# A change to a kernel

A Trainium2 kernel in Tile. Each change is traced through the code before it is run; then its result is given, and at the end why.

## The inputs

The reference program's inputs, by name, type and shape:

~~~text
L0_attn_hidden_states: float32 [2, 1024, 512]
L0_attn_Wq: float32 [512, 1024]
L0_attn_Wk: float32 [512, 1024]
L0_attn_Wv: float32 [512, 2048]
L0_attn_Wg: float32 [512, 2048]
L0_attn_Ws: float32 [512, 1024]
L0_attn_Wo: float32 [2048, 512]
L0_attn_g_norm_weight: float32 [128]
L0_ffn_w_router: float32 [2, 512]
L0_ffn_w_fc: float32 [2, 2048, 512]
L0_ffn_w_proj: float32 [2, 512, 2048]
~~~

## The kernel

This version passes the check below. Parts that the changes do not touch are left out, as marked.

~~~python
from contextlib import ExitStack
import concourse.bass as bass
import concourse.tile as tile
from concourse.ap import dram_disjoint_views
from concourse import mybir
from concourse.bass import ts
from concourse.masks import make_identity
from concourse._compat import with_exitstack
F32 = mybir.dt.float32
AF = mybir.ActivationFunctionType
ALU = mybir.AluOpType
AX = mybir.AxisListType
P = 128
B, T, D = 2, 1024, 512
NT = B * T // P
NBLK = B * T // 512
DC = D // P
NE, HID = 2, 2048
HQ = 512
NHQ = HID // HQ
H, DK, DV, M = 16, 64, 128, 64
HG = 4
NG = H // HG
NPR = HG // 2
NC = T // P
EPS = 1e-5
NSLOT = 17 * P
# ... lines 28 to 35 stand in the diff
    ctx: ExitStack,
    tc: tile.TileContext,
    x_in: bass.AP,
    w_fc: bass.AP,
    w_proj: bass.AP,
    w_router: bass.AP,
    w_q: bass.AP,
    w_ks: bass.AP,
    w_v: bass.AP,
    w_g: bass.AP,
    w_o: bass.AP,
    g_norm: bass.AP,
    out: bass.AP,
):
    nc = tc.nc
    PSUM = bass.MemoryType.PSUM
    const = ctx.enter_context(tc.tile_pool(name="const", bufs=1))
    large = ctx.enter_context(tc.tile_pool(name="large", bufs=14))
    wpool = ctx.enter_context(tc.tile_pool(name="wq", bufs=2))
    work = ctx.enter_context(tc.tile_pool(name="work", bufs=2))
    small = ctx.enter_context(tc.tile_pool(name="small", bufs=3))
    ps2 = ctx.enter_context(tc.tile_pool(name="ps2", bufs=2, space=PSUM))
    ps1 = ctx.enter_context(tc.tile_pool(name="ps1", bufs=1, space=PSUM))
    def token_rows(ph):
        return [large_tile([P, 4, ROW], f"x{ph}_{blk}") for blk in range(NBLK)]
    def large_tile(shape, name):
# ... lines 62 to 73 stand in the diff
    nc.gpsimd.memset(ones, 1.0)
    causal = const.tile([P, NPR, P], F32, tag="causal", name="causal")
    for h in range(NPR):
        nc.gpsimd.affine_select(
            out=causal[:, h, :],
            in_=ones,
            pattern=[[1, P]],
            compare_op=ALU.is_ge,
            fill=0.0,
            base=0,
            channel_multiplier=-1,
# ... lines 85 to 90 stand in the diff
    nc.vector.tensor_tensor(
        wd, wrow[:, :, :, 0].rearrange("p q c -> p c q"),
        wrow[:, :, :, 1].rearrange("p q c -> p c q"), ALU.subtract,
    )
    wd = wd.rearrange("p c q -> p (c q)")
    toki = const.tile([P, NT], mybir.dt.int32, tag="toki", name="toki")
    nc.gpsimd.iota(toki, pattern=[[P, NT]], base=0, channel_multiplier=1)
    tokid = const.tile([P, NT], F32, tag="tokid", name="tokid")
    nc.gpsimd.tensor_copy(tokid, toki)
    tili = const.tile([P, NT], mybir.dt.int32, tag="tili", name="tili")
# ... lines 101 to 113 stand in the diff
    gn = const.tile([P, 1], F32, tag="gn", name="gn")
    nc.sync.dma_start(out=gn, in_=g_norm)
    gnh = const.tile([P, 1], F32, tag="gnh", name="gnh")
    nc.vector.tensor_scalar(gnh, gn, 0.5, None, ALU.mult)
    sk_st, sv_st = [], []
    for b in range(B):
        sk = const.tile([P, NPR, 2 * M], F32, tag=f"sk{b}", name=f"sk{b}")
        sv = const.tile([P, NPR, 2 * DV], F32, tag=f"sv{b}", name=f"sv{b}")
        nc.gpsimd.memset(sk, 0.0)
# ... lines 123 to 128 stand in the diff
    x1_views = dram_disjoint_views(x1, NSLOT // P)
    out_views = dram_disjoint_views(out.rearrange("n p d -> (n p) d"), NSLOT // P)
    def load_w(src, name):
# ... lines 132 to 155 stand in the diff
        return small.tile(shape, dt, tag=tag, name=name, bufs=bufs)
    def load_expert(src, e, ck, name):
        t = large_tile([P, src.shape[2]], name)
        nc.sync.dma_start(
            out=t, in_=src[bass.ds(e * NHQ + ck, 1), :, :].rearrange("o p f -> p (o f)")
# ... lines 161 to 169 stand in the diff
            self.before = small_t([P, NT], "bef", f"bef{ph}")
            self.pos = small_t([P, NT], "pos", f"pos{ph}", mybir.dt.int32)
            self.own = small_t([P, NPASS], "own", f"own{ph}")
            self.seen = self.ranked = self.done = 0
        def feed(self):
            V, i = nc.vector, self.seen
            nm = f"{self.ph}_{i}"
            row = self.rows[i // 4][:, i % 4, :]
            st = small.tile([P, 6], F32, tag="bnst", name=f"bnst{nm}")
            V.bn_stats(st, row[:, 0:D])
            V.bn_aggr(row[:, D : D + 2], st)
            prod = work.tile([P, D], F32, tag="prod", name=f"pr{nm}", bufs=1)
            V.scalar_tensor_tensor(
                prod, row[:, 0:D], row[:, D : D + 1], wd, ALU.subtract, ALU.mult,
                accum_out=row[:, D + 2 : D + 3],
            )
            self.seen += 1
# ... lines 187 to 196 stand in the diff
            g = slice(i0, i0 + n)
            rows = self.rows[i0 // 4][:, i0 % 4 : i0 % 4 + n, :]
            nm = f"{ph}_{i0}"
            V.tensor_scalar(e1[:, g].unsqueeze(2), rows[:, :, D + 2 : D + 3], 0.0, None, ALU.is_lt)
            V.tensor_tensor_scan(
                run[:, g], ones[:, 0:n], e1[:, g],
                run[:, i0 - 1 : i0] if i0 else 0.0, ALU.mult, ALU.add,
            )
            V.tensor_tensor(before[:, g], run[:, g], e1[:, g], ALU.subtract)
# ... lines 206 to 213 stand in the diff
            V.tensor_tensor(self.pos[:, g], r0, r1, ALU.add)
            rstd = rows[:, :, D + 1 : D + 2]
            nc.scalar.activation(rstd, rstd, AF.Sqrt, bias=eps)
            V.reciprocal(rstd, rstd)
            for i in range(i0, i0 + n):
                nc.gpsimd.indirect_dma_start(
                    out=xs_views[i][:, :],
                    out_offset=bass.IndirectOffsetOnAxis(ap=self.pos[:, i : i + 1], axis=0),
                    in_=rows[:, i - i0, :],
# ... lines 223 to 246 stand in the diff
            nc.sync.dma_start(
                out=raw,
                in_=xs[bass.ds(self.first[ps], n * P), :].rearrange("(j p) f -> p j f", p=P),
            )
# ... lines 251 to 258 stand in the diff
            k = small_t([P, 1], "k", f"k{ph}")
# ... lines 260 to 270 stand in the diff
            V.tensor_scalar(f0, own[:, 0:1], float(self.passes[0] * P), None, ALU.mult)
            for j in range(1, NPASS):
                start = float(self.starts[j] * P + REGION)
                V.tensor_scalar(f1, f0, -1.0, start, ALU.mult, ALU.add)
                V.scalar_tensor_tensor(f[:, j : j + 1], f0, 2.0, own[:, j : j + 1], ALU.mult, ALU.mult)
                V.scalar_tensor_tensor(
                    f[:, j : j + 1], own[:, j : j + 1], -start, f[:, j : j + 1], ALU.mult, ALU.add
                )
                V.tensor_tensor(f[:, j : j + 1], f[:, j : j + 1], f1, ALU.add)
                if j < NPASS - 1:
                    V.scalar_tensor_tensor(
                        f0, own[:, j : j + 1], float(self.passes[j] * P), f0, ALU.mult, ALU.add
                    )
            V.tensor_scalar(tab[:, 2 : 2 + NPASS], own, -1.0, 1.0, ALU.mult, ALU.add)
            V.tensor_copy(tab[:, 3 + NPASS :], f[:, 1:])
            ld = nc.sync.value_load
            for e in range(NE):
                end = ld(tab[0:1, e : e + 1], min_val=e * REGION, max_val=e * REGION + NT * P)
                for t in range(1 + e):
                    nc.sync.dma_start(
                        out=xs_views[NT + e][bass.ds(end + t * P, P), :], in_=blank
                    )
            for j in range(1, NPASS):
                self.first.append(ld(
                    tab[0:1, 2 + NPASS + j : 3 + NPASS + j],
# ... lines 296 to 305 stand in the diff
            nc.vector.tensor_tensor(
                d.unsqueeze(2), raw[:, :, D + 1 : D + 2], raw[:, :, D + 2 : D + 3], ALU.mult
            )
            nc.vector.scalar_tensor_tensor(mw, d, -1.0, d, ALU.mult, ALU.min)
# ... lines 310 to 315 stand in the diff
                nc.vector.tensor_scalar(
                    xn, raw[:, j, 0:D], raw[:, j, D : D + 1], raw[:, j, D + 1 : D + 2],
                    ALU.subtract, ALU.mult,
                )
                tp = ps1.tile([P, DC, P], F32, tag="tr", name=f"lt{ph}_{ps}_{j}")
# ... lines 321 to 327 stand in the diff
            nc.scalar.activation(r, h, AF.Relu, scale=0.5)
            t = work.tile([P, n], F32, tag="sq", name=f"t{nm}")
            nc.vector.scalar_tensor_tensor(t, h, 0.5, r, ALU.mult, ALU.add)
            at = work.tile([P, n], F32, tag=A_TAGS[hc], name=f"a{nm}", bufs=3)
            nc.scalar.activation(at, t, AF.Square)
            return at
        def hidden(ps, ck, xT, wfc, a):
            n = PASSES[ps] * P
            for hc in range(HQ // P):
                nm = f"{ph}_{ps}_{ck}_{hc}"
                hp = ps2.tile([P, n], F32, tag="pj", name=f"hp{nm}")
                for dc in range(DC):
                    nc.tensor.matmul(
                        hp,
                        lhsT=wfc[:, dc * HQ + hc * P : dc * HQ + (hc + 1) * P],
                        rhs=xT[:, dc, :],
                        start=(dc == 0), stop=(dc == DC - 1),
                    )
                a.append(activate(hp, hc, nm))
                yield
        def token_sums(ps, xT):
            lo, hi = slice(0, 256), slice(256, 512)
            T = large_tile([P, 4, 2, 256], f"T{ph}_{ps}")
            V = nc.vector
            V.tensor_tensor(T[:, 0], xT[:, 0:2, hi], xT[:, 0:2, lo], ALU.subtract)
            V.tensor_tensor(T[:, 1], xT[:, 2:4, hi], T[:, 0], ALU.subtract)
            V.tensor_tensor(T[:, 2], xT[:, 2:4, hi], xT[:, 0:2, hi], ALU.subtract)
            V.tensor_tensor(T[:, 3], xT[:, 2:4, lo], T[:, 1], ALU.subtract)
            return T
        def weight_sums(ps, ck, wfc):
            w = wfc.rearrange("p (k d h) -> p k d h", k=2, d=2)
            lo, hi = slice(0, 256), slice(256, 512)
            S = large_tile([P, 4, 2, 256], f"S{ph}_{ps}_{ck}")
            G = nc.gpsimd
            G.tensor_tensor(S[:, 0], w[:, 0, :, hi], w[:, 1, :, hi], ALU.add)
            G.tensor_tensor(S[:, 1], S[:, 0], w[:, 0, :, lo], ALU.subtract)
            G.tensor_tensor(S[:, 2], w[:, 0, :, lo], w[:, 0, :, hi], ALU.subtract)
            G.tensor_tensor(S[:, 3], w[:, 1, :, lo], S[:, 1], ALU.subtract)
            return S
        def hidden_fast(ps, ck, xT, T, wfc, S, a):
            w = wfc.rearrange("p (k d h) -> p k d h", k=2, d=2)
            lo, hi = slice(0, 256), slice(256, 512)
            a += [None] * 4
            for q in range(2):
                nm = f"{ph}_{ps}_{ck}_{q}"
                first, second = ts(q, P), slice(256 + q * P, 256 + (q + 1) * P)
                U = ps2.tile([P, 256], F32, tag="pj", name=f"hU{nm}")
                V = ps2.tile([P, 256], F32, tag="pj", name=f"hV{nm}")
                C = ps1.tile([P, 256], F32, tag="st", name=f"hC{nm}")
                def product(bank, left, right, start):
                    for d in range(2):
                        nc.tensor.matmul(
                            bank, lhsT=left[:, d, :], rhs=right[:, d, :],
                            start=start and d == 0, stop=d == 1, skip_group_check=True,
                        )
                def keep(name):
                    t = work.tile([P, 256], F32, tag=name, name=f"{name}{nm}")
                    nc.scalar.copy(t, U)
                    return t
                hA = work.tile([P, 512], F32, tag="oT", name=f"hA{nm}")
                hB = work.tile([P, 512], F32, tag="oT", name=f"hB{nm}")
                product(U, w[:, 0, :, first], xT[:, 0:2, lo], True)
                p1 = keep("rC")
                product(V, S[:, 0, :, first], T[:, 0], True)
                product(C, w[:, 1, :, first], xT[:, 2:4, lo], True)
                nc.vector.tensor_tensor(hA[:, lo], C, p1, ALU.add)
                yield
                product(U, S[:, 1, :, first], T[:, 1], False)
                u2 = keep("e")
                yield
                product(U, S[:, 2, :, first], T[:, 2], False)
                u3 = keep("uT")
                nc.vector.tensor_tensor(hB[:, hi], V, u3, ALU.add)
                yield
                product(U, w[:, 1, :, second], T[:, 3], False)
                nc.scalar.copy(hB[:, lo], U)
                a[q + 2] = activate(hB, q + 2, nm + "b")
                yield
                product(V, S[:, 3, :, first], xT[:, 2:4, hi], False)
                nc.vector.tensor_tensor(hA[:, hi], V, u2, ALU.add)
                a[q] = activate(hA, q, nm + "a")
        def project(ps, ck, a, wp, ops, raw, mw):
            for j in range(PASSES[ps]):
                if ck == 0:
                    pool, tag = OP_TAGS[j]
                    ops.append(pool.tile([P, D], F32, tag=tag, name=f"op{ph}_{ps}_{j}"))
                for hc in range(HQ // P):
                    nc.tensor.matmul(
                        ops[j], lhsT=a[hc][:, ts(j, P)], rhs=wp[:, ts(hc, D)],
                        start=(ck == 0 and hc == 0), stop=(ck == NHQ - 1 and hc == HQ // P - 1),
                    )
                    yield
                if ck == NHQ - 1:
                    y = raw[:, j, 0:D]
                    nc.vector.scalar_tensor_tensor(
# ... lines 423 to 434 stand in the diff
        for ps in range(NPASS):
# ... lines 436 to 489 stand in the diff
                nc.tensor.matmul(
                    pj, lhsT=xT[u.blk][:, dc, ts(u.c % 4, P)], rhs=w[:, ts(dc, 512)],
                    start=(dc == 0), stop=(dc == DC - 1),
                )
            return pj
        def keys_slots(u):
            pj = project_tokens(u, u.wks, "pks")
            u.k = work.tile([P, HG * DK], F32, tag="k", name=f"k{u.nm}")
            nc.scalar.copy(u.k, pj[:, 0 : HG * DK])
            u.E = work.tile([P, HG * M], F32, tag="E", name=f"E{u.nm}", bufs=3)
            nc.vector.tensor_scalar(u.E, pj[:, HG * DK :], -32.0, 32.0, ALU.max, ALU.min)
            nc.scalar.activation(u.E, u.E, AF.Exp)
        def values(u):
            pj = project_tokens(u, u.wv, "pv")
            u.v = work.tile([P, HG * DV], F32, tag="v", name=f"v{u.nm}", bufs=3)
            nc.scalar.copy(u.v, pj)
        def gates(u):
            pj = project_tokens(u, u.wg, "pg")
            th = work.tile([P, HG * DV], F32, tag="th", name=f"th{u.nm}")
            nc.scalar.activation(th, pj, AF.Tanh, scale=0.5)
            u.sg = work.tile([P, HG * DV], F32, tag="sg", name=f"sg{u.nm}", bufs=3)
            nc.vector.scalar_tensor_tensor(u.sg, th, 1.0, pj, ALU.add, ALU.mult)
        def queries(u, prev):
            if u.c % 4:
                u.qT = prev.qT
                return
            u.qT = work.tile([P, NPR, 512], F32, tag="qT", name=f"qT{u.nm}")
            for pr in range(NPR):
                pj = ps2.tile([P, 512], F32, tag="pj", name=f"pq{u.nm}_{pr}")
                for dc in range(DC):
                    c0 = dc * HG * DK + pr * P
                    nc.tensor.matmul(
                        pj, lhsT=u.wq[:, c0 : c0 + P], rhs=xT[u.blk][:, dc, :],
                        start=(dc == 0), stop=(dc == DC - 1),
                    )
                nc.scalar.mul(u.qT[:, pr, :], pj, DK ** -0.5)
        def transpose_keys_slots(u):
            tp = ps1.tile([P, 2 * NPR, P], F32, tag="tr", name=f"tk{u.nm}")
# ... lines 528 to 532 left out
        def masked_products(u, name, lT, rT):
            m = work.tile([P, HG, P], F32, tag="msk", name=f"{name}{u.nm}", bufs=3)
            for j in range(2):
                r = slice(j * 64, (j + 1) * 64)
                pp = ps2.tile([P, NPR, P], F32, tag="at", name=f"{name}p{u.nm}_{j}")
# ... lines 538 to 558 left out
            op = ps1.tile([P, NPR, P], F32, tag="ok", name=f"ok{u.nm}")
# ... lines 560 to 573 left out
        def slot_softmax(u):
            tp = ps1.tile([P, HG, M], F32, tag="st", name=f"ts{u.nm}")
# ... lines 576 to 587 left out
        def update_key_state(u):
            if u.c == NC - 1:
                return
            sp = ps1.tile([P, NPR, 2 * M], F32, tag="st", name=f"skp{u.nm}")
# ... lines 592 to 596 left out
            for j in range(2):
                r, m = slice(j * DK, (j + 1) * DK), ts(j, M)
                st = sk_st[u.b][r, :, m]
# ... lines 600 to 603 left out
        def transpose_u(u):
            tp = ps1.tile([P, NPR, P], F32, tag="tr", name=f"tu{u.nm}")
# ... lines 606 to 609 left out
            u.uT = work.tile([P, NPR, P], F32, tag="uT", name=f"uT{u.nm}")
# ... lines 611 to 613 left out
        def outputs(u):
# ... lines 615 to 627 left out
            sq = work.tile([P, HG, DV], F32, tag="sq", name=f"sq{u.nm}")
            nc.scalar.activation(sq, op, AF.Square)
            ms = small.tile([P, HG, 1], F32, tag="ms", name=f"ms{u.nm}")
            nc.vector.tensor_reduce(ms, sq, AX.X, ALU.add)
            nc.vector.tensor_tensor(ms, ms, u.rs, ALU.mult)
            nc.vector.tensor_tensor(ms, ms, u.rs, ALU.mult)
            nc.scalar.activation(ms, ms, AF.Sqrt, bias=eps, scale=1.0 / DV)
            nc.vector.reciprocal(ms, ms)
            nc.vector.tensor_tensor(ms, ms, u.rs, ALU.mult)
            sg = u.sg.rearrange("p (h v) -> p h v", h=HG)
            nc.gpsimd.tensor_tensor(sg, sg, ms.to_broadcast([P, HG, DV]), ALU.mult)
            u.og = work.tile([P, HG, DV], F32, tag="og", name=f"og{u.nm}")
            nc.vector.tensor_tensor(u.og, op, sg, ALU.mult)
        def update_value_state(u):
            if u.c == NC - 1:
                return
            sp = ps1.tile([P, NPR, DV], F32, tag="st", name=f"svp{u.nm}")
            for h in range(HG):
                j = h % 2
                nc.tensor.matmul(
                    sp[j * M : (j + 1) * M, h // 2, :],
                    lhsT=u.E[:, ts(h, M)], rhs=u.v[:, ts(h, DV)], start=True, stop=True,
                )
            for j in range(2):
                r, v = slice(j * M, (j + 1) * M), ts(j, DV)
                st = sv_st[u.b][r, :, v]
                if u.c == 0:
                    nc.vector.tensor_copy(st, sp[r, :, :])
                else:
                    nc.vector.tensor_tensor(st, sp[r, :, :], st, ALU.add)
        def transpose_out(u):
            tp = ps1.tile([P, HG, P], F32, tag="tr", name=f"to{u.nm}")
            for h in range(HG):
                nc.tensor.transpose(tp[:, h, :], u.og[:, h, :], ident)
# ... lines 662 to 668 stand in the diff
                    start=(h == 0), stop=(h == HG - 1),
                )
            x = rows[u.blk][:, u.c % 4, 0:D]
            nc.vector.tensor_tensor(x, pj, x, ALU.add)
# ... lines 673 to 680 stand in the diff
                    u.i = b * NC + c
                    u.blk = u.i // 4
# ... lines 683 to 728 stand in the diff
    from concourse.bass_utils import run_bass_kernel_spmd
    a = {k.removeprefix("L0_"): np.asarray(v) for k, v in inputs.items()}
    def columns(w, per):
        return w.reshape(DC, P, -1, per).transpose(2, 1, 0, 3)
    fc = a["ffn_w_fc"].reshape(NE, NHQ, HQ, DC, P).transpose(0, 1, 4, 3, 2)
    proj = a["ffn_w_proj"].reshape(NE, D, NHQ, HQ // P, P).transpose(0, 2, 4, 3, 1)
    ks = np.concatenate(
        [columns(a["attn_Wk"], HG * DK), columns(a["attn_Ws"], HG * M)], axis=3
    )
    laid = {
        "x": a["attn_hidden_states"].reshape(NT, P, D),
        "w_fc": fc.reshape(NE * NHQ, P, DC * HQ),
        "w_proj": proj.reshape(NE * NHQ, P, HQ // P * D),
        "w_router": a["ffn_w_router"].reshape(NE, DC, P).transpose(2, 1, 0).reshape(P, DC * NE),
        "w_q": columns(a["attn_Wq"], HG * DK).reshape(NG, P, -1),
        "w_ks": ks.reshape(NG, P, -1),
        "w_v": columns(a["attn_Wv"], HG * DV).reshape(NG, P, -1),
        "w_g": columns(a["attn_Wg"], HG * DV).reshape(NG, P, -1),
        "w_o": a["attn_Wo"].reshape(NG, HG, DV, D).transpose(0, 2, 1, 3).reshape(NG, P, -1),
        "g_norm": a["attn_g_norm_weight"].reshape(P, 1),
    }
    nc = bacc.Bacc("TRN2", target_bir_lowering=False, num_devices=1)
    arrays, args = {}, []
    for name, v in laid.items():
        v = np.ascontiguousarray(v)
        arrays[f"in_{name}_dram"] = v
        args.append(
            nc.dram_tensor(f"in_{name}_dram", v.shape, mybir.dt.from_np(v.dtype), kind="ExternalInput").ap()
        )
    args.append(nc.dram_tensor("out_0_dram", (NT, P, D), F32, kind="ExternalOutput").ap())
# ... lines 759 to 761 left out
    return r.results[0]["out_0_dram"].reshape(B, T, D)
~~~

## The check

Each version is built for the chip and then run in the instruction-level simulator with its race detector on. The run must end, and the outputs must be finite and agree with the reference within bounds. A version can fail by a data race, a semaphore race, a deadlock, NaN or inf, wrong values, a read of memory that it has not written, or a refusal by the build. The simulator fills memory that was never written with NaN and refuses most reads of bytes that still belong to an earlier tile. Tile gives a tile its slot at its first write; tiles of one tag take their slots in the order in which the code first writes them, while other ready work may be reordered; a deadlock over slots is found when the kernel is built. The race detector takes semaphore waits and drains, with what follows from them, as order. Queue order serves between TensorE's matmuls and transposes, except in the row-tile case below; on another engine it does not order a compute instruction's write after an earlier compute instruction's read, whatever the distance. It also counts as data races, when nothing orders them, two engines on one PSUM bank and 32-partition quadrant, reads included; two matmuls from different row tiles of one tiling mode into one bank and quadrant; and two Pool instructions in which different Q7 cores both read or both write the same 16 partitions, the cores being counted from each operand's start partition. A wait on an engine's compute instruction covers its earlier compute instructions. Most reads of SBUF or PSUM bytes last written under another tensor's name are refused, padding included.

## Change 1, to the kernel above

~~~diff
--- before.py
+++ after.py
@@ -28,8 +28,11 @@
 REGION = NSLOT + P
 ROW = D + 4
 NOTOK = 1 << 20
-FIRST = ((2, 4, 4, 4, 2, 1), (4, 4, 4, 2, 2), 1)
-LAST = ((4, 4, 4, 2, 2, 1), (4, 4, 4, 2, 1, 1), 2)
+def x1_block(blk):
+    return (blk + NBLK // 2) % NBLK
+NTB = T // P
+FIRST = ((2, 4, 2, 4, 1, 4), (4, 4, 4, 2, 2))
+LAST = ((4, 4, 4, 2, 2, 1), (4, 4, 4, 2, 1, 1))
 NPASS = 6
 @with_exitstack
 def tile_macaron(
@@ -62,12 +65,15 @@
         return large.tile(shape, F32, tag="big", name=name)
     rows = token_rows(0)
     wrow = wpool.tile([P, P, DC, NE], F32, tag="wq", name="wrow")
-    nc.scalar.dma_start(
-        out=wrow.rearrange("p q c e -> p (q c e)"),
-        in_=w_router.rearrange("q f -> (q f)").unsqueeze(0).to_broadcast([P, P * DC * NE]),
-    )
     for i in range(NT):
-        (nc.scalar if 0 < i < 4 else nc.sync).dma_start(out=rows[i // 4][:, i % 4, 0:D], in_=x_in[i])
+        (nc.scalar if i in (1, 3) else nc.sync).dma_start(
+            out=rows[i // 4][:, i % 4, 0:D], in_=x_in[i]
+        )
+        if i == 1:
+            nc.sync.dma_start(
+                out=wrow.rearrange("p q c e -> p (q c e)"),
+                in_=w_router.rearrange("q f -> (q f)").unsqueeze(0).to_broadcast([P, P * DC * NE]),
+            )
     ident = const.tile([P, P], F32, tag="ident", name="ident")
     make_identity(nc, ident)
     ones = const.tile([P, P], F32, tag="ones", name="ones")
@@ -85,6 +91,8 @@
         )
     eps = const.tile([P, 1], F32, tag="eps", name="eps")
     nc.gpsimd.memset(eps, EPS)
+    warm = const.tile([P, 1], F32, tag="warm", name="warm")
+    nc.scalar.activation(warm, eps, AF.Sqrt)
     strict = const.tile([P, P], F32, tag="strict", name="strict")
     nc.gpsimd.tensor_tensor(strict, causal[:, 0, :], ident, ALU.subtract)
     wd = const.tile([P, DC, P], F32, tag="wd", name="wd")
@@ -101,13 +109,13 @@
     nc.gpsimd.iota(tili, pattern=[[P, NT]], base=0, channel_multiplier=0)
     tile0 = const.tile([P, NT], F32, tag="tile0", name="tile0")
     nc.gpsimd.tensor_copy(tile0, tili)
-    def number_tokens(rows):
-        for blk in range(NBLK):
-            nc.gpsimd.tensor_copy(
-                rows[blk][:, :, ROW - 1 : ROW].bitcast(mybir.dt.int32),
-                toki[:, ts(blk, 4)].unsqueeze(2),
-            )
-    number_tokens(rows)
+    def number_tokens(rows, blk, to):
+        nc.gpsimd.tensor_copy(
+            rows[blk][:, :, ROW - 1 : ROW].bitcast(mybir.dt.int32),
+            toki[:, ts(to, 4)].unsqueeze(2),
+        )
+    for blk in range(NBLK):
+        number_tokens(rows, blk, x1_block(blk))
     blank = const.tile([P, ROW], F32, tag="blank", name="blank")
     nc.gpsimd.memset(blank[:, 0 : ROW - 1], 0.0)
     nc.gpsimd.memset(blank[:, ROW - 1 : ROW].bitcast(mybir.dt.int32), NOTOK)
@@ -123,6 +131,10 @@
         nc.gpsimd.memset(sv, 0.0)
         sk_st.append(sk)
         sv_st.append(sv)
+    sloti = work.tile([P, 2 * P], mybir.dt.int32, tag="e", name="sloti")
+    nc.gpsimd.iota(sloti, pattern=[[1, 2 * P]], base=0, channel_multiplier=0)
+    slot = work.tile([P, 2 * P], F32, tag="uT", name="slot")
+    nc.gpsimd.tensor_copy(slot, sloti)
     xs = tc.dram_tile([NE * REGION, ROW], F32, name="xs")
     xs_views = dram_disjoint_views(xs, NT + NE)
     x1 = tc.dram_tile([NT * P, D], F32, name="x1")
@@ -132,24 +144,26 @@
         t = large_tile([P, src.shape[1]], name)
         nc.sync.dma_start(out=t, in_=src)
         return t
-    def layernorm_T(x, blk, ph):
-        xT = large_tile([P, DC, 512], f"xnT{ph}_{blk}")
-        for j in range(4):
-            nm = f"{ph}_{blk}_{j}"
-            st = small.tile([P, 6], F32, tag="bnst", name=f"bnst{nm}")
-            nc.vector.bn_stats(st, x[:, j, 0:D])
-            mv = small.tile([P, 2], F32, tag="mv", name=f"mv{nm}")
-            nc.vector.bn_aggr(mv, st)
-            rstd = small.tile([P, 1], F32, tag="rstd", name=f"rstd{nm}")
-            nc.scalar.activation(rstd, mv[:, 1:2], AF.Sqrt, bias=eps)
-            nc.vector.reciprocal(rstd, rstd)
-            xn = work.tile([P, D], F32, tag="og", name=f"xn{nm}")
-            nc.vector.tensor_scalar(xn, x[:, j, 0:D], mv[:, 0:1], rstd, ALU.subtract, ALU.mult)
-            tp = ps1.tile([P, DC, P], F32, tag="tr", name=f"lt{nm}")
-            for dc in range(DC):
-                nc.tensor.transpose(tp[:, dc, :], xn[:, ts(dc, P)], ident)
-            nc.scalar.copy(xT[:, :, ts(j, P)], tp)
-        return xT
+    def layernorm_T(src, xT, b, ph):
+        for blk in range(2 * b, 2 * b + 2):
+            xT[blk] = large_tile([P, DC, 512], f"xnT{ph}_{blk}")
+            for j in range(4):
+                nm = f"{ph}_{blk}_{j}"
+                x = work.tile([P, D], F32, tag="xr", name=f"xr{nm}")
+                nc.sync.dma_start(out=x, in_=src[ts(x1_block(blk) * 4 + j, P), :])
+                st = small.tile([P, 6], F32, tag="bnst", name=f"bnst{nm}")
+                nc.vector.bn_stats(st, x)
+                mv = small.tile([P, 2], F32, tag="mv", name=f"mv{nm}")
+                nc.vector.bn_aggr(mv, st)
+                rstd = small.tile([P, 1], F32, tag="rstd", name=f"rstd{nm}")
+                nc.scalar.activation(rstd, mv[:, 1:2], AF.Sqrt, bias=eps)
+                nc.vector.reciprocal(rstd, rstd)
+                nc.vector.tensor_scalar(x, x, mv[:, 0:1], rstd, ALU.subtract, ALU.mult)
+                tp = ps1.tile([P, DC, P], F32, tag="tr", name=f"ln{nm}")
+                for dc in range(DC):
+                    nc.tensor.transpose(tp[:, dc, :], x[:, ts(dc, P)], ident)
+                nc.scalar.copy(xT[blk][:, :, ts(j, P)], tp)
+                yield
     A_TAGS = ("kET", "v", "sg", "msk")
     OP_TAGS = ((ps2, "at"), (ps2, "at"), (ps1, "ok"), (ps1, "ov"))
     def small_t(shape, tag, name, dt=F32, bufs=2):
@@ -161,9 +175,9 @@
         )
         return t
     class Mixture:
-        def __init__(self, ph, plan):
-            self.ph, self.rows = ph, None
-            self.passes, self.groups, self.lead = plan
+        def __init__(self, ph, plan, split):
+            self.ph, self.rows, self.split = ph, None, split
+            self.passes, self.groups = plan
             self.starts = [sum(self.passes[:j]) for j in range(NPASS)]
             self.e1 = small_t([P, NT], "e1", f"e1{ph}")
             self.run = small_t([P, NT], "run", f"run{ph}")
@@ -187,10 +201,6 @@
             if self.seen == self.ranked + self.groups[self.done]:
                 self.rank(self.groups[self.done])
                 self.done += 1
-                if self.done == self.lead:
-                    self.lead_pass()
-                elif self.done == len(self.groups):
-                    self.rest()
         def rank(self, n):
             V, ph, e1, run, before = nc.vector, self.ph, self.e1, self.run, self.before
             i0 = self.ranked
@@ -206,8 +216,8 @@
             rp = ps1.tile([P, NT], F32, tag="st", name=f"rp{nm}")
             nc.tensor.matmul(rp[:, 0:n], lhsT=strict, rhs=e1[:, g], start=True, stop=False)
             nc.tensor.matmul(rp[:, 0:n], lhsT=ones, rhs=before[:, g], start=False, stop=True)
-            r0 = small_t([P, n], "r0", f"r0{nm}")
-            r1 = small_t([P, n], "r1", f"r1{nm}")
+            r0 = self.r0 = small_t([P, n], "r0", f"r0{nm}")
+            r1 = self.r1 = small_t([P, n], "r1", f"r1{nm}")
             V.tensor_tensor(r0, tokid[:, g], rp[:, 0:n], ALU.subtract)
             V.scalar_tensor_tensor(r1, rp[:, 0:n], float(REGION), r0, ALU.add, ALU.subtract)
             V.tensor_tensor(r1, r1, e1[:, g], ALU.mult)
@@ -223,24 +233,58 @@
                     in_offset=None,
                 )
             self.ranked += n
-        def count(self, name):
-            total = ps1.tile([P, 1], F32, tag="ok", name=f"{name}p{self.ph}")
-            n = self.ranked
-            nc.tensor.matmul(total, lhsT=ones, rhs=self.run[:, n - 1 : n], start=True, stop=True)
+        def count(self, name, *ns):
+            total = ps1.tile([P, len(ns)], F32, tag="tr", name=f"{name}p{self.ph}")
+            for i, n in enumerate(ns):
+                nc.tensor.matmul(
+                    total[:, i : i + 1], lhsT=ones, rhs=self.run[:, n - 1 : n],
+                    start=True, stop=True,
+                )
             return total
         def lead_pass(self):
             V, ph, own = nc.vector, self.ph, self.own
             half = self.passes[0] * P
-            total = self.count("nl")
+            total = self.count("nl", self.ranked)
             tab = small_t([P, 2], "ltab", f"ltab{ph}", mybir.dt.int32)
+            self.base = small_t([P, 1], "base", f"base{ph}")
+            V.tensor_scalar(tab[:, 0:1], total, float(half), None, ALU.is_ge)
+            V.tensor_scalar(self.base, total, float(half), float(REGION), ALU.is_ge, ALU.mult)
+            V.tensor_copy(tab[:, 1:2], self.base)
             V.tensor_scalar(own[:, 0:1], total, float(half), None, ALU.is_lt)
-            V.tensor_scalar(tab[:, 0:1], total, float(half), None, ALU.is_ge)
-            V.tensor_scalar(tab[:, 1:2], total, float(half), float(REGION), ALU.is_ge, ALU.mult)
             ld = nc.sync.value_load
             self.ex = [ld(tab[0:1, 0:1], min_val=0, max_val=1)]
             self.first = [ld(tab[0:1, 1:2], min_val=0, max_val=REGION)]
             self.wfc0 = load_expert(w_fc, self.ex[0], 0, f"wfc{ph}_0_0")
+            self.wp0 = load_expert(w_proj, self.ex[0], 0, f"wp{ph}_0_0")
             self.raw0 = self.load_tokens(0)
+        def pick(self):
+            V, n, s = nc.vector, self.ranked, self.passes[0] * P
+            rel = small_t([P, n], "rel", "rel")
+            V.scalar_tensor_tensor(rel, self.r0, self.base, self.r1, ALU.subtract, ALU.add)
+            one = work.tile([P, n, s], F32, tag="qT", name="one")
+            for i in range(n):
+                last = V.tensor_scalar(one[:, i, :], slot, rel[:, i : i + 1], None, ALU.is_equal)
+            xT = large_tile([P, DC, s], "xsT_0")
+            for half in range(2):
+                pp = ps2.tile([P, 2, s], F32, tag="at", name=f"pick{half}")
+                for dc in range(2):
+                    for i in range(n):
+                        nc.tensor.matmul(
+                            pp[:, dc, :], lhsT=self.xn[i][:, ts(2 * half + dc, P)],
+                            rhs=one[:, i, :], start=(i == 0), stop=(i == n - 1),
+                        )
+                nc.scalar.copy(xT[:, 2 * half : 2 * half + 2, :], pp)
+            return xT, last
+        def normalize(self):
+            self.xn = []
+            for i in range(self.ranked):
+                row = self.rows[0][:, i, :]
+                xn = work.tile([P, D], F32, tag=("og", "sq")[i // 2], name=f"xn0_{i}")
+                nc.vector.tensor_scalar(
+                    xn, row[:, 0:D], row[:, D : D + 1], row[:, D + 1 : D + 2],
+                    ALU.subtract, ALU.mult,
+                )
+                self.xn.append(xn)
         def load_tokens(self, ps):
             n = self.passes[ps]
             raw = large_tile([P, n, ROW], f"xs{self.ph}_{ps}")
@@ -251,8 +295,9 @@
             return raw
         def rest(self):
             V, ph, own = nc.vector, self.ph, self.own
-            n1 = small_t([P, 1], "n1", f"n1s{ph}")
-            V.tensor_copy(n1, self.count("n1"))
+            n1 = small_t([P, 2], "n1", f"n1s{ph}")
+            V.tensor_copy(n1, self.count("n1", NTB, NT))
+            n0, n1 = n1[:, 0:1], n1[:, 1:2]
             tab = small_t([P, 2 + 2 * NPASS], "tab", f"tab{ph}", mybir.dt.int32)
             V.tensor_scalar(tab[:, 0:1], n1, -1.0, float(NT * P), ALU.mult, ALU.add)
             V.tensor_scalar(tab[:, 1:2], n1, float(REGION), None, ALU.add)
@@ -260,11 +305,24 @@
             lt = small_t([P, NT], "lt", f"lt{ph}")
             V.tensor_scalar(lt, tile0, n1, float(NT * P), ALU.add, ALU.is_lt)
             V.tensor_reduce(k, lt, AX.X, ALU.add)
-            for j, cap in enumerate(self.passes):
-                if j:
-                    V.tensor_scalar(own[:, j : j + 1], k, float(cap), None, ALU.is_ge)
-                if j < NPASS - 1:
-                    V.scalar_tensor_tensor(k, own[:, j : j + 1], -float(cap), k, ALU.mult, ALU.add)
+            fixed = [0]
+            if self.split:
+                j = NPASS - 1
+                fixed.append(j)
+                V.tensor_tensor(own[:, j : j + 1], n1, n0, ALU.subtract)
+                V.tensor_scalar(
+                    own[:, j : j + 1], own[:, j : j + 1], float(self.passes[j] * P), None, ALU.is_le
+                )
+            for j in fixed:
+                V.scalar_tensor_tensor(
+                    k, own[:, j : j + 1], -float(self.passes[j]), k, ALU.mult, ALU.add
+                )
+            free = sorted(set(range(NPASS)) - set(fixed), key=lambda j: (-self.passes[j], j))
+            for j in free:
+                cap = float(self.passes[j])
+                V.tensor_scalar(own[:, j : j + 1], k, cap, None, ALU.is_ge)
+                if j != free[-1]:
+                    V.scalar_tensor_tensor(k, own[:, j : j + 1], -cap, k, ALU.mult, ALU.add)
             f0 = small_t([P, 1], "f0", f"f0{ph}")
             f1 = small_t([P, 1], "f1", f"f1{ph}")
             f = small_t([P, NPASS], "f", f"f{ph}")
@@ -296,10 +354,10 @@
                     min_val=0, max_val=NE * REGION - self.passes[j] * P,
                 ))
                 self.ex.append(ld(tab[0:1, 2 + j : 3 + j], min_val=0, max_val=1))
-    def ffn(m, views, feed_rest):
+    def ffn(m, views):
         ph, PASSES = m.ph, m.passes
         first, ex = m.first, m.ex
-        def transpose_tokens(ps, raw):
+        def weigh_tokens(ps, raw):
             n = PASSES[ps]
             mw = small_t([P, n], "mw", f"mw{ph}_{ps}")
             d = small_t([P, n], "d", f"d{ph}_{ps}")
@@ -310,6 +368,9 @@
             nc.scalar.activation(mw, mw, AF.Exp)
             nc.vector.tensor_scalar(mw, mw, 2.0, 2.0, ALU.mult, ALU.add)
             nc.vector.reciprocal(mw, mw)
+            return mw
+        def transpose_tokens(ps, raw):
+            n = PASSES[ps]
             xT = large_tile([P, DC, n * P], f"xsT{ph}_{ps}")
             for j in range(n):
                 xn = work.tile([P, D], F32, tag="og", name=f"xn{ph}_{ps}_{j}")
@@ -321,7 +382,7 @@
                 for dc in range(DC):
                     nc.tensor.transpose(tp[:, dc, :], xn[:, ts(dc, P)], ident)
                 nc.scalar.copy(xT[:, :, ts(j, P)], tp)
-            return xT, mw
+            return xT
         def activate(h, hc, nm):
             n = h.shape[-1]
             r = work.tile([P, n], F32, tag="th", name=f"r{nm}")
@@ -423,12 +484,15 @@
                         y, ops[j], mw[:, j : j + 1], y, ALU.mult, ALU.add
                     )
                     tok = raw[:, j, ROW - 1 : ROW].bitcast(mybir.dt.int32)
+                    to, most = views[m.starts[ps] + j], NT * P - 1
+                    if m.split and ps == NPASS - 1:
+                        to, most = to[0:T, :], T - 1
                     nc.gpsimd.indirect_dma_start(
-                        out=views[m.starts[ps] + j],
+                        out=to,
                         out_offset=bass.IndirectOffsetOnAxis(ap=tok, axis=0),
                         in_=y,
                         in_offset=None,
-                        bounds_check=NT * P - 1,
+                        bounds_check=most,
                         oob_is_err=False,
                     )
         pending = None
@@ -436,54 +500,74 @@
             ops = []
             for ck in range(NHQ):
                 if ps == 0 and ck == 0:
-                    wfc, raw = m.wfc0, m.raw0
-                    xT, mw = transpose_tokens(0, raw)
-                    while feed_rest and m.seen < NT:
-                        m.feed()
+                    wfc, wp, raw = m.wfc0, m.wp0, m.raw0
+                    if m.split:
+                        m.normalize()
+                        xT, last = m.pick()
+                    else:
+                        xT = transpose_tokens(0, raw)
                 else:
                     wfc = load_expert(w_fc, ex[ps], ck, f"wfc{ph}_{ps}_{ck}")
-                wp = load_expert(w_proj, ex[ps], ck, f"wp{ph}_{ps}_{ck}")
-                if ck == 1 and ps + 1 < NPASS:
+                    wp = load_expert(w_proj, ex[ps], ck, f"wp{ph}_{ps}_{ck}")
+                if ck == (0 if ps else 2) and ps + 1 < NPASS:
                     raw_next = m.load_tokens(ps + 1)
                 a = []
                 if PASSES[ps] == 4:
                     if ck == 0:
-                        T = token_sums(ps, xT)
-                    steps = hidden_fast(ps, ck, xT, T, wfc, weight_sums(ps, ck, wfc), a)
+                        Ts = token_sums(ps, xT)
+                    steps = hidden_fast(ps, ck, xT, Ts, wfc, weight_sums(ps, ck, wfc), a)
                 else:
                     steps = hidden(ps, ck, xT, wfc, a)
+                yield ps, ck
                 for _ in steps:
                     for _ in range(2 if PASSES[ps] == 4 and pending else 0):
                         next(pending, None)
+                    yield ps, ck
+                if ps == 0 and ck == 0:
+                    mw = weigh_tokens(0, raw)
+                    if m.split:
+                        with tc.issue_after(last.ins):
+                            while m.seen < NT:
+                                m.feed()
+                if ps == 0 and ck == 1:
+                    m.rest()
                 if ck == NHQ - 1 and ps + 1 < NPASS:
-                    xT_next, mw_next = transpose_tokens(ps + 1, raw_next)
+                    mw_next = weigh_tokens(ps + 1, raw_next)
+                    xT_next = transpose_tokens(ps + 1, raw_next)
                 for _ in pending or ():
                     pass
                 pending = project(ps, ck, a, wp, ops, raw, mw)
-            raw, xT, mw = raw_next, xT_next, mw_next
+            if ps + 1 < NPASS:
+                raw, xT, mw = raw_next, xT_next, mw_next
         for _ in pending:
             pass
     class Unit:
         pass
-    def attention(ph, then):
-        rows = then.rows = token_rows(ph)
-        xT = []
-        for blk in range(NBLK):
+    class Attention:
+        def __init__(self, ph):
+            self.ph, self.rows, self.xT, self.weights = ph, [None] * NBLK, [None] * NBLK, {}
+        def norm(self, b):
+            return layernorm_T(x1, self.xT, b, self.ph)
+        def load_rows(self, blk):
+            self.rows[blk] = large_tile([P, 4, ROW], f"x{self.ph}_{blk}")
             for j in range(4):
-                dma = nc.scalar if blk == 0 else nc.sync
-                dma.dma_start(out=rows[blk][:, j, 0:D], in_=x1[ts(blk * 4 + j, P), :])
-            xT.append(layernorm_T(rows[blk], blk, ph))
-        number_tokens(rows)
-        weights = {}
-        def group_weights(g):
-            if g not in weights:
-                wq = wpool.tile([P, DC * HG * DK], F32, tag="wq", name=f"wq{g}")
+                nc.sync.dma_start(
+                    out=self.rows[blk][:, j, 0:D], in_=x1[ts(x1_block(blk) * 4 + j, P), :]
+                )
+            number_tokens(self.rows, blk, blk)
+        def group_weights(self, b, g):
+            if (b, g) not in self.weights:
+                wq = wpool.tile([P, DC * HG * DK], F32, tag="wq", name=f"wq{b}_{g}")
+                wks = load_w(w_ks[g], f"wks{b}_{g}")
                 nc.sync.dma_start(out=wq, in_=w_q[g])
-                weights[g] = (
-                    load_w(w_ks[g], f"wks{g}"), wq, load_w(w_v[g], f"wv{g}"),
-                    load_w(w_g[g], f"wg{g}"), load_w(w_o[g], f"wo{g}"),
-                )
-            return weights[g]
+                self.weights[b, g] = (
+                    wks, wq, load_w(w_v[g], f"wv{b}_{g}"),
+                    load_w(w_g[g], f"wg{b}_{g}"), load_w(w_o[g], f"wo{b}_{g}"),
+                )
+            return self.weights[b, g]
+    def attention(att, then, then_steps):
+        rows, xT = att.rows, att.xT
+        then.rows = rows
         def project_tokens(u, w, name):
             pj = ps2.tile([P, 512], F32, tag="pj", name=f"{name}{u.nm}")
             for dc in range(DC):
@@ -662,7 +746,8 @@
             u.oT = work.tile([P, HG, P], F32, tag="oT", name=f"oT{u.nm}")
             nc.scalar.activation(u.oT, tp, AF.Copy, scale=gnh)
         def project_out(u):
-            pj = ps2.tile([P, D], F32, tag="pj", name=f"po{u.nm}")
+            tag = "at" if u.i >= NT - 2 and u.g == NG - 1 else "pj"
+            pj = ps2.tile([P, D], F32, tag=tag, name=f"po{u.nm}")
             for h in range(HG):
                 nc.tensor.matmul(
                     pj, lhsT=u.oT[:, h, :], rhs=u.wo[:, ts(h, D)],
@@ -673,8 +758,8 @@
             if u.g == NG - 1:
                 then.feed()
         units = []
-        for g in range(NG):
-            for b in range(B):
+        for b in range(B):
+            for g in range(NG):
                 for c in range(NC):
                     u = Unit()
                     u.g, u.b, u.c = g, b, c
@@ -683,46 +768,73 @@
                     u.nm = f"_{g}_{u.i}"
                     units.append(u)
         n = len(units)
+        norm = att.norm(1)
         for i in range(n + 2):
             cur = units[i] if i < n else None
             mid = units[i - 1] if 1 <= i <= n else None
             old = units[i - 2] if i >= 2 else None
+            def step():
+                if not cur:
+                    next(then_steps)
             if mid:
                 slot_scores(mid)
             if cur:
-                cur.wks, cur.wq, cur.wv, cur.wg, cur.wo = group_weights(cur.g)
+                cur.wks, cur.wq, cur.wv, cur.wg, cur.wo = att.group_weights(cur.b, cur.g)
                 keys_slots(cur)
+            step()
             if mid:
                 slot_softmax(mid)
             if old:
                 transpose_out(old)
             if cur:
                 values(cur)
+            step()
             if mid:
                 transpose_u(mid)
             if old:
                 project_out(old)
+            step()
             if mid:
                 update_key_state(mid)
                 slot_weights(mid)
             if cur:
                 gates(cur)
+            step()
             if mid:
                 outputs(mid)
                 update_value_state(mid)
+            step()
             if cur:
                 transpose_keys_slots(cur)
                 running_sum(cur, mid)
                 queries(cur, mid)
                 scores(cur)
-    first_mixture = Mixture(0, FIRST)
-    last_mixture = Mixture(2, LAST)
+                if cur.g == NG - 1 and cur.b == 0:
+                    next(norm)
+                if cur.g == 0 and cur.c in (1, 2):
+                    att.load_rows(2 * cur.b + cur.c - 1)
+                if cur.g == NG - 1 and cur.b == B - 1:
+                    if cur.c == 2:
+                        then.lead_pass()
+                    elif cur.c == 4:
+                        next(then_steps)
+    first_mixture = Mixture(0, FIRST, True)
+    last_mixture = Mixture(2, LAST, False)
+    att = Attention(1)
     first_mixture.rows = rows
     for i in range(FIRST[1][0]):
         first_mixture.feed()
-    ffn(first_mixture, x1_views, True)
-    attention(1, last_mixture)
-    ffn(last_mixture, out_views, False)
+    first_mixture.lead_pass()
+    norm = att.norm(0)
+    for ps, ck in ffn(first_mixture, x1_views):
+        if ps == NPASS - 1 and ck >= 2:
+            next(norm, None)
+    for _ in norm:
+        pass
+    last_steps = ffn(last_mixture, out_views)
+    attention(att, last_mixture, last_steps)
+    for _ in last_steps:
+        pass
 def kernel(**inputs):
     import numpy as np
     import concourse.bacc as bacc
~~~

### Trace

1. Hunks in order.
- `x1_block`, new plans: FIRST passes (2,4,2,4,1,4).
- The `wrow` DMA moves to sync; `warm` is added.
- `number_tokens` takes a target block; `sloti` (tag "e") and `slot` (tag "uT").
- `layernorm_T` becomes a generator reading `x1` into tag "xr".
- `Mixture`: `split`; `feed` loses `lead_pass`/`rest`; `count` moves to tag "tr"; `base`, `wp0`, `pick`, `normalize`; new ownership in `rest`.
- `ffn` becomes a generator; `weigh_tokens`; the last split pass scatters into `to[0:T, :]`.
- `Attention` class, batch-major units, "at" for the last `po`, interleaved `then_steps`.
- The driver runs `norm(0)` inside the last pass of the first mixture.

2. Token numbering. `x1_block` maps 0,1,2,3 to 2,3,0,1. Batch 0 gets ids 1024..2047, batch 1 ids 0..1023. `norm(0)` reads `x1` tiles 8..15, rows 1024..2047, the batch-0 rows. `load_rows` renumbers with `blk, blk`, so `out` receives natural order. The mapping is consistent.

3. Does pass 5 hold only batch-1 tokens? Passes 0..4 total 13 tiles, all six 17. Pass 5 goes to expert 0 when n1−n0 ≤ 512, so expert 0 holds at least 512 batch-1 tokens; otherwise expert 1 holds more than 512. Slots are in token order, so the last 512 real tokens of the owner are batch 1. An owner given exactly ceil(count/128) tiles has pass 5 start at most 512 before its end. Expert 1 gets 17−k tiles, possibly one spare, which starts pass 5 later still. Free capacities 4,4,2,1 (passes 1,3,2,4) sum to 11, and greedy choice covers 0..11. After the fixed passes k must lie in 0..11: k near 8 gives 8−6=2 up to 8. In range. `bounds_check=T-1` drops nothing real.

4. Order of `norm(0)` reads against scatters. The first `next(norm)` comes at the yield of (5,2). `project` of pass 4, ck 3, was drained in (5,0), so all scatters of passes 0..4 are traced earlier and the read depends on them. The later pass-5 scatter names rows 0..1023, the reads rows 1024 and up: disjoint. `norm(1)` and `load_rows(2,3)` are traced after the first `ffn` ends and read rows 0..1023 after those writes.

5. `pick`. n=4, s=256. `pos=r0+r1`, so `rel=r0−base+r1=pos−base`. Owner tokens give 0..255 matches, others fall outside. The owner has at least 256 of 512 tokens (total≥256 gives expert 1, else expert 0 holds more than 256), so each column has exactly one 1. `pp` is [P,2,256] fp32, 2 KiB, one bank; the group dc=0 finishes before `start` of dc=1, and the Trainium skill page "PSUM — Partial Sum Buffer" states that first_mm clears bits only, so the data stays. `count` with two columns works the same way. `xn` takes og,og,sq,sq, two slots each, all free. `one` is 4 KiB, the size of `qT`. `rank` replaced the variance by rstd in place before `normalize` reads it.

6. `slot` and `sloti`. `slot` is read only by `pick`; the next "uT" tiles are in pass 1, with a second slot free. `sloti` is released after one copy. Iota and copy keep each partition on its own core.

7. `issue_after(last.ins)`: the feeds follow the last one-hot on DVE; `pick` reads `r0`,`r1` of the first rank, and the second rank takes the other slot. No cycle forms.

8. Tag "big", 14 slots, first mixture. Pass 0: 4 rows, wfc0, wp0, raw0, xsT_0 = 8, then wfc,wp of ck 1 = 10. Rows free after the feeds. Pass 5 at ck 2–3: raw, xT, T, wfc, S, wp, previous wp, xnT_0, xnT_1 = 9, plus next weights 12. Fits.

9. Tag "big" in attention, last stretch (b=1, g=3). Live: rows 0..3 (rows 0,1 freed after their feeds in b=0,g=3, scattered), so rows 2,3; xT 2,3; wks, wv, wg, wo of g=3 = 8. At c=2 `lead_pass` adds wfc0, wp0, raw0 = 11. At c=4 xsT = 12. At i=64, steps; wks, wv, wg, xT free once unit 63 projects. Fits. Is `lead_pass` valid? By then 8 tiles of batch 0 are ranked plus none of batch 1: total over 1024 tokens, half=512, and the owner holds at least 512. `raw0` reads slots already scattered. At b=0,g=3: rows 0,1, xT 0..3, four weights = 10, then group (1,0) four more = 14 at worst, with xT 0,1 and old weights freeing as unit 31 completes; `load_rows(2)` comes later. Holders are all released by earlier traced work.

10. Feeds before `rest` in the last mixture. Step count: `next` at c=4 reaches the yield before steps of (0,0). `hidden_fast` yields 4 times per q, 8 in total. i=64 has five steps (yields 1..5), i=65 five more: yields 6,7,8, then the ninth resumes, finishes q=1, runs `weigh_tokens`, starts ck 1 and stops at its first yield; the tenth runs one step of ck 1. The feed of unit 63 occurs in `project_out` at i=65 before the third step. `rest` runs after ck 1's steps, after all 16 feeds.

11. Slot interleave at i=64,65: do ffn tiles and attention tiles of one tag block each other? "pj": U and V hold both slots across yields, which is why `po` for u.i≥14 moves to "at". At i=64 old is unit 62 (u.i=14), at i=65 unit 63: both covered. "st": C is written and read within one step. "oT", two slots: the first step at i=64 writes hA (`hA[:, lo]`), slot one. Then `transpose_out(62)` writes oT_62, slot two. Second step: `product(U,…T[:,1])`, `keep("e")`. `project_out(62)` reads oT_62 and frees it. Third step writes `hB[:, hi]`, taking that slot. Fourth step activates hB, fifth activates hA and starts q=1: hA' written, needing a slot freed by hA or hB, both traced. i=65: first step is U/keep only; `transpose_out(63)` takes the second slot; second step writes hB' before `project_out(63)` is traced. hB' waits for a slot: hA' is freed only after hB' stage and V; oT_63 is freed by `project_out(63)`, whose matmuls do not depend on hB'. Tile may reorder ready work, so `po` can run and free the slot.

12. Other shared tags. "uT": u3 in step three, uT_63 live until `outputs`: two slots suffice. "sg","v","msk" have three; `at` with hc=2 uses "sg": sg_62 is freed after og, sg_63 live. "th","sq","rC","e": short lives, but the lifetimes of `rC` and `e` in attention are in lines left out. `ops` take "at","ok","ov" only from i=65, when `project` advances at the tenth step, after attention's last uses are traced.

13. Space. New: "xr" 2×2 KiB, small tiles. Large 14×8256 B ≈ 113 KiB, wq 8 KiB; the work total cannot be formed from the printed lines.

14. Weighing. No certain fault appears. The riskiest access is the `norm(0)` read of `x1` rows 1024+ against indirect scatters, ordered by trace and closed by `to, most = to[0:T, :], T - 1`; next is the "oT" wait at i=65, resolved by `project_out(63)` on "at". A pass is forecast, with deadlock the main residual risk.

Verdict before the run: it passes the check (chance of passing: 62 in 100).

### Result

The version passed the check.

## Why change 1 passed

A near version deadlocked:

~~~text
DeadlockException: Deadlock detected!
Tile po_3_14_11462 (needed by I-11463, InstMatmult from kernel.py::751) is waiting for a slot of tag 'pj' of pool 'ps2' (bufs=2); all of that tag's slots are held by hU2_0_0_0_11421, hV2_0_0_0_11422.
Tile hB2_0_0_0_11425 (needed by I-11494, InstTensorTensor from kernel.py::461) is waiting for a slot of tag 'oT' of pool 'work' (bufs=2); all of that tag's slots are held by hA2_0_0_0_11424, oT_3_14_11451.
If the tiles on a line above must be live at the same time, raise bufs= for their tag or give some of them another tag.
  line 870, in kernel: with tile.TileContext(nc) as tc:
~~~

From that version to this one:

~~~diff
--- before.py
+++ after.py
@@ -235,5 +235,5 @@
             self.ranked += n
         def count(self, name, *ns):
-            total = ps1.tile([P, len(ns)], F32, tag="ok", name=f"{name}p{self.ph}")
+            total = ps1.tile([P, len(ns)], F32, tag="tr", name=f"{name}p{self.ph}")
             for i, n in enumerate(ns):
                 nc.tensor.matmul(
@@ -747,5 +747,6 @@
             nc.scalar.activation(u.oT, tp, AF.Copy, scale=gnh)
         def project_out(u):
-            pj = ps2.tile([P, D], F32, tag="pj", name=f"po{u.nm}")
+            tag = "at" if u.i >= NT - 2 and u.g == NG - 1 else "pj"
+            pj = ps2.tile([P, D], F32, tag=tag, name=f"po{u.nm}")
             for h in range(HG):
                 nc.tensor.matmul(
~~~

The weakest place is the end of `attention`, where `step()` runs `hidden_fast` between attention stages. `U` and `V` hold both "pj" slots across yields. At i=64, `hA[:, lo]` takes one "oT" slot and `transpose_out` takes the other.

With `tag="pj"`, the message's cycle closes:
- `po_3_14` waits for `hU2_0_0_0` or `hV2_0_0_0`.
- `U` is last read by the copy into `hB[:, lo]`.
- `V` is read into `hB[:, hi]` before its final product, on which `hA[:, hi]` depends.
- `hB2_0_0_0` waits for `hA2_0_0_0` or `oT_3_14`, and `oT_3_14` is released only by the matmuls into `po_3_14`.

The deciding rule comes from the message, not a skill page: a tile waits while all `bufs=2` slots of its tag are held.

The line `tag = "at" if u.i >= NT - 2 and u.g == NG - 1 else "pj"` breaks the cycle. NT − 2 is 14, so it covers tiles 14 and 15, the two projected once `cur` is None. No tile of `ffn` holds "at" then, because `ops` first takes it at the tenth step, after both. Tile 15 on "pj" would likely block the same way (not run). The other line that differs, the tag in `count`, touches neither "pj" nor "oT", so it is no part of the printed cycle; it was not run alone. The original kernel used "pj" safely because `ffn` began only after `attention` ended. The pass settles nothing about the chip.

The trace in hindsight. Step 11 decided it: "U and V hold both slots across yields", with units 62 and 63 covered.

Step 9 is false at "At c=4 xsT = 12". That same `next(then_steps)` also allocates `T` and `S` before yielding, which makes 14 on the step's own list. That list still holds xT 2, which the printed code last reads at c=3, so 13 of the 14 "big" slots are needed at c=4.

Step 14 ranked the `norm(0)` read first and the i=65 wait second. The near version's deadlock forms at i=64.

Step 4 assumed how the builder orders accesses through the `x1` views. Step 12 rested on left-out lines for `rC`, `e` and `uT`. Step 13 formed no space total. The pass settles these doubts and the slot doubts for the build and simulator.

To carry over. When two generators are interleaved over shared pool tags, list for each tag the tiles held across every yield. Then check that the instruction releasing a slot does not itself need a slot of a tag that the other stream fills.
